# A change to a kernel

A Trainium2 kernel in raw Bass. Each change is traced through the code before it is run; then its result is given, and at the end why.

## The inputs

From the reference program:

~~~python
kernel_name = 'mk_lm_tower_d2_tok_ids512_r4_0f3d0c'
~~~

The reference program's inputs, by name, type and shape:

~~~text
x: int32 [4, 512]
L0_tok_emb_table: float32 [16, 89]
L0_tok_proj_w: float32 [528, 39]
L0_tok_proj_b: float32 [39]
L0_attn_W_q: float32 [8, 128, 64]
L0_attn_W_k: float32 [8, 128, 64]
L0_attn_W_v: float32 [8, 128, 64]
L0_attn_W_o: float32 [8, 64, 128]
L0_ffn_router_w: float32 [128, 4]
L0_ffn_router_b: float32 [4]
L0_ffn_enc_w1: float32 [4, 128, 256]
L0_ffn_enc_b1: float32 [4, 256]
L0_ffn_enc_w2: float32 [4, 256, 256]
L0_ffn_enc_b2: float32 [4, 256]
L0_ffn_enc_g: float32 [4, 256]
L0_ffn_enc_beta: float32 [4, 256]
L0_ffn_attn_in_w: float32 [4, 256, 768]
L0_ffn_attn_in_b: float32 [4, 768]
L0_ffn_attn_out_w: float32 [4, 256, 256]
L0_ffn_attn_out_b: float32 [4, 256]
L0_ffn_lstm_wi_f: float32 [4, 256, 1024]
L0_ffn_lstm_wh_f: float32 [4, 256, 1024]
L0_ffn_lstm_b_f: float32 [4, 1024]
L0_ffn_lstm_wi_b: float32 [4, 256, 1024]
L0_ffn_lstm_wh_b: float32 [4, 256, 1024]
L0_ffn_lstm_b_b: float32 [4, 1024]
L0_ffn_sig_w1: float32 [4, 512, 256]
L0_ffn_sig_b1: float32 [4, 256]
L0_ffn_sig_w2: float32 [4, 256, 256]
L0_ffn_sig_b2: float32 [4, 256]
L0_ffn_tan_w1: float32 [4, 512, 256]
L0_ffn_tan_b1: float32 [4, 256]
L0_ffn_tan_w2: float32 [4, 256, 256]
L0_ffn_tan_b2: float32 [4, 256]
L0_ffn_dec_w1: float32 [4, 256, 256]
L0_ffn_dec_b1: float32 [4, 256]
L0_ffn_dec_w2: float32 [4, 256, 128]
L0_ffn_dec_b2: float32 [4, 128]
L0_ffn_dec_g: float32 [4, 128]
L0_ffn_dec_beta: float32 [4, 128]
L1_attn_A_log: float32 [64]
L1_attn_B_mat: float32 [64, 128]
L1_attn_C_mat: float32 [128, 64]
L1_attn_D_vec: float32 [128]
L1_attn_dt_w: float32 [1, 128]
L1_attn_dt_b: float32 [1]
L1_attn_gamma: float32 [128]
L1_attn_beta: float32 [128]
L1_ffn_W1: float32 [128, 128]
L1_ffn_b1: float32 [128]
L1_ffn_W2: float32 [128, 128]
L1_ffn_b2: float32 [128]
~~~

## The kernel

This version passes the check below. Parts that the changes do not touch are left out, as marked.

~~~python
import concourse.bass as bass
from concourse import mybir
# ... lines 3 to 8 stand in the diff
ACT = mybir.ActivationFunctionType
AX = mybir.AxisListType
P = 128
B, S, D = 4, 512, 128
TOK = B * S
TILES = TOK // P
BT = S // P
EPS = 1e-5
VOCAB, D_EMB = 16, 89
# ... lines 18 to 21 left out
BF = B * N_FRAMES
AH, ADK = 8, 64
E, DM, NH, DH = 4, 256, 16, 16
KH = DM // P
G4 = 4 * DM
NST = 64
def columns(*widths):
    at, out = 0, {}
# ... lines 30 to 34 left out
ATT, ATT_W = columns(("aow", KH * DM), ("wi", 2 * KH * G4))
# ... lines 36 to 38 left out
BLOCKS = G4 // P
# ... lines 40 to 60 left out
class Core:
    def __init__(self, nc, ctx):
        self.nc, self.ctx = nc, ctx
        self.bank = [ctx.enter_context(nc.psum_tensor(f"bank{i}", [P, 512], F32)) for i in range(8)]
# ... lines 65 to 69 left out
    def sb(self, ctx, name, shape, dt=F32):
        return ctx.enter_context(self.nc.sbuf_tensor(name, shape, dt))
    def sems(self, tag, names):
        made = [self.stage.enter_context(self.nc.semaphore(f"{tag}_{n}")) for n in names.split()]
        self.made += made
        return made
    def run(self, stage, d):
        self.made = []
# ... lines 78 to 80 left out
def embed(core, d):
    nc = core.nc
    half = BF // 2 * VOCAB
    with ExitStack() as ctx:
# ... lines 85 to 102 left out
        loaded, zeroed, placed, cast, hot, dft_done, squared, summed, mag_ready, enc_done, enc_ready, h_done, h_kept = \
# ... lines 104 to 214 left out
def causal_attention(core, d):
    nc, bank = core.nc, core.bank
    PAIRS_IN = AH // 2
# ... lines 218 to 222 left out
    with ExitStack() as ctx:
# ... lines 224 to 230 left out
        pT = core.sb(ctx, "apT", [P, 2, 5, S])
        negmax = core.sb(ctx, "anegmax", [P, 2, BT, 2])
# ... lines 233 to 253 left out
        with nc.Block() as block:
# ... lines 255 to 420 left out
            def _(act):
# ... lines 422 to 425 left out
                def exponent(u):
                    pair, qt = divmod(u, BT)
                    for head in range(2):
                        act.wait_ge(maxed, 2 * u + head + 1)
                        if pair >= 2 and head == 0:
                            act.wait_ge(turned, 5 * (pair - 1))
                        nc.scalar.activation(p[:, pair % 2, head, qt, 0:width(qt)],
                                             bank[SCORE_BANKS[u % 2][head]][:, 0:width(qt)], ACT.Exp,
                                             bias=negmax[:, pair % 2, qt, head:head + 1],
                                             accum_out=total[:, pair % 2, qt, head:head + 1]).then_inc(exped, 1)
# ... lines 436 to 441 left out
                def keep_values(pair):
                    b, n = divmod(pair, PAIRS_IN)
                    act.wait_ge(valued, pair + 1)
                    nc.scalar.activation(qT[:, n, b * S:(b + 1) * S], bank[6][:], ACT.Copy).then_inc(out_kept, 1)
# ... lines 446 to 463 left out
def router(core, d):
    nc = core.nc
    with ExitStack() as ctx:
# ... lines 467 to 474 left out
        loaded, logits_mm, step, shifted_ready, ex_ready = core.sems("ro", "loaded mm step shifted ex")
        with nc.Block() as block:
# ... lines 477 to 488 left out
            def _(dve):
# ... lines 490 to 493 left out
                nc.vector.tensor_tensor(logit[:], core.bank[0][:, 0:TILES * E].rearrange("p (t e) -> p t e", e=E),
                                        rb[:].unsqueeze(1).broadcast_to([P, TILES, E]), ALU.add).then_inc(step, 1)
                dve.wait_ge(step, 1)
                nc.vector.tensor_reduce(top[:], logit[:], AX.X, ALU.max).then_inc(step, 1)
                dve.wait_ge(step, 2)
                nc.vector.tensor_tensor(shifted[:], logit[:], wide(top[:]), ALU.subtract).then_inc(shifted_ready, 1)
                dve.wait_ge(ex_ready, 1)
                nc.vector.tensor_reduce(total[:], ex[:], AX.X, ALU.add).then_inc(step, 1)
# ... lines 502 to 506 left out
            def _(act):
                act.wait_ge(shifted_ready, 1)
                nc.scalar.activation(ex[:], shifted[:], ACT.Exp).then_inc(ex_ready, 1)
def experts_encode(core, d):
    nc, bank = core.nc, core.bank
    with ExitStack() as ctx:
        steps = E * B
        w = core.sb(ctx, "ew", [P, 2, ENC_W])
        cols = core.sb(ctx, "ecols", [P, 2, COLS_W])
        rows = core.sb(ctx, "erows", [P, 2, 2, 2, DM])
        qbs = core.sb(ctx, "eqbs", [P, 2, KH])
        h1 = core.sb(ctx, "eh1", [P, 2, KH, S])
        h2 = core.sb(ctx, "eh2", [P, 2, BT, DM])
# ... lines 520 to 527 stand in the diff
        var = core.sb(ctx, "evar", [P, BT])
        std = core.sb(ctx, "estd", [P, BT])
        rstd = core.sb(ctx, "erstd", [P, BT])
        (qbs_done, h1_mm, h1_kept, h2_mm, h2_kept, stats_done, mv_done, var_done, std_done, rstd_done, normed,
         hn_turned, hT_kept, qk_mm, q_kept, k_kept, v_mm, v_kept) = core.sems(
# ... lines 533 to 539 stand in the diff
            width = {"ew1": DM, "ew2": DM, "qkv": 3 * DM}[name]
            at = ENC[name] + part * width + lo
            return w[:, s // B % 2, at:at + n]
        def col(s, name, part):
            return cols[:, s // B % 2, COLS[name] + part:COLS[name] + part + 1]
# ... lines 545 to 548 left out
        with nc.Block() as block:
            @block.sync
            def _(sp):
                def load_expert(e):
                    half = e % 2
                    for lo, hi, signal in ((0, ENC["ew2"], ew1_in), (ENC["ew2"], ENC["qkv"], ew2_in),
                                           (ENC["qkv"], ENC_W, qkv_in)):
                        sp.dma_start(w[:, half, lo:hi], d["w_encode"][e, :, lo:hi]).then_inc(signal[half], 16)
                        if lo == 0:
                            sp.dma_start(cols[:, half], d["cols"][e]).then_inc(vectors_in[half], 16)
                            for n, name in enumerate(("eb2", "vb")):
                                for twice in range(2):
# ... lines 561 to 589 stand in the diff
                def encode1(b):
# ... lines 591 to 619 left out
                def project(b, side):
# ... lines 621 to 654 left out
            def _(dve):
                def norm(b):
                    if b % B == 0:
                        half = b // B % 2
                        dve.wait_ge(vectors_in[half], 5 * 16 * (b // B // 2 + 1))
                        nc.vector.tensor_scalar(qbs[:, half], cols[:, half, COLS["qb"]:COLS["qb"] + KH],
                                                float(DH) ** -0.5, None, ALU.mult).then_inc(qbs_done, 1)
                    for pair in range(2):
                        dve.wait_ge(h2_mm, 2 * b + pair + 1)
                        nc.vector.tensor_tensor(h2[:, b % 2, 2 * pair:2 * pair + 2],
                                                bank[2 + pair][:].rearrange("p (t n) -> p t n", t=2), rows[:, b // B % 2, 0],
# ... lines 666 to 676 left out
                    dve.wait_ge(rstd_done, b + 1)
# ... lines 678 to 708 stand in the diff
                        dve.wait_ge(v_mm, 2 * b + pair + 1)
                        nc.vector.tensor_tensor(
                            vx[:, b % 2, 2 * pair:2 * pair + 2, :, 0:DH].rearrange("p t h r -> p (t h) r"),
# ... lines 712 to 720 stand in the diff
                    if b % B == 0:
# ... lines 722 to 725 left out
                                             ).then_inc(h1_kept, 1)
# ... lines 727 to 742 stand in the diff
                    if b < steps - 1:
                        relu(b + 1)
                    act.wait_ge(hn_turned, b + 1)
# ... lines 746 to 754 stand in the diff
                        act.wait_ge(qbs_done, b // B + 1)
# ... lines 756 to 768 stand in the diff
    nc, bank = core.nc, core.bank
    core.lstm = core.ctx.enter_context(ExitStack())
    core.wh = core.sb(core.lstm, "wh", [P, 2 * E * KH * G4])
    (wh_in,) = core.sems("ba", "whin")
# ... lines 773 to 785 stand in the diff
        on = core.xn[:, 0:BT * NH * DH // D].rearrange("p t d -> p (t d)").rearrange(
            "p (t h r) -> p t h r", t=BT, h=NH)
# ... lines 788 to 819 stand in the diff
            return bank[(2, 3, 4, 7)[n] if slab == SLABS - 1 else 7]
        def project_bank(slab, n):
            return bank[(4, 7)[n] if slab == SLABS - 1 else 7]
# ... lines 823 to 834 stand in the diff
                def load_out_weights(e):
                    sp.dma_start(w[:, 0:ATT["wi"]], d["w_attend"][e, :, 0:ATT["wi"]]).then_inc(out_w_in, 16)
                def load_in_weights(e, way):
                    lo, hi = (ATT["wi"] + (way + n) * KH * G4 for n in range(2))
                    sp.dma_start(w[:, lo:hi], d["w_attend"][e, :, lo:hi]).then_inc(wi_in[way], 16)
                def load_columns(e):
                    sp.dma_start(cols[:], d["cols"][e]).then_inc(cols_in, 16)
                def store_products(slab, way):
# ... lines 843 to 919 stand in the diff
                                                pT[:, h % RING, kt], start=kt == 0, stop=kt == BT - 1)
                    last.then_inc(valued, 1)
                def turn_values(slab, qt):
                    if qt == 0:
                        pe.wait_ge(o_kept, 4 * (slab + 1))
                        if slab > 0:
                            pe.wait_ge(z_kept, NH * slab)
                    elif slab < SLABS - 1:
                        pe.wait_ge(on_done, BT * slab + qt)
                    for g in range(4):
                        last = nc.tensor.transpose(turn_bank(slab, qt)[:, g * P:(g + 1) * P],
                                                   o[:, g, qt * P:(qt + 1) * P], core.ident[:])
                    last.then_inc(o_turned, 1)
                def turn_divided(slab, k):
                    pe.wait_ge(on_done, BT * (slab + 1))
                    if k > 0 and slab < SLABS - 1:
                        pe.wait_ge(oT_kept, KH * slab + k)
                    for qt in range(BT):
                        last = nc.tensor.transpose(turn_bank(slab, k)[:, qt * P:(qt + 1) * P],
                                                   on[:, qt, k * NH // KH:(k + 1) * NH // KH].rearrange("p h r -> p (h r)"),
                                                   core.ident[:])
                    last.then_inc(on_turned, 1)
                def project(slab, m):
# ... lines 943 to 952 left out
                    last.then_inc(a_mm, 1)
                def product(slab, n, k):
                    way, block = divmod(n, BLOCKS)
                    if k == 0:
                        held = len(LATE_BANKS) if slab == SLABS - 1 else 1
                        if n == 0:
                            pe.wait_ge(a_kept, KH * (slab + 1))
                        elif n >= held:
# ... lines 961 to 964 left out
                    last = nc.tensor.matmul(product_bank(slab, n)[:], w[:, at:at + P], aT[:, k], start=k == 0,
# ... lines 966 to 1013 stand in the diff
                    turn_divided(SLABS - 1, k)
                for m in range(KH):
                    project(SLABS - 1, m)
                for n in range(NH):
                    for k in range(KH):
                        product(SLABS - 1, n, k)
# ... lines 1020 to 1030 stand in the diff
                    if qt == 0 and slab > 0:
                        dve.wait_ge(on_turned, KH * slab)
                        dve.wait_ge(on_done, BT * slab)
                    nc.vector.reciprocal(inv[:, qt], heads[:, :, DH]).then_inc(inverted, 1)
                    dve.wait_ge(inverted, BT * slab + qt + 1)
                    nc.vector.tensor_tensor(on[:, qt], heads[:, :, 0:DH],
                                            inv[:, qt].unsqueeze(2).broadcast_to([P, NH, DH]), ALU.mult).then_inc(on_done, 1)
                def keep_product(slab, n):
                    way, block = divmod(n, BLOCKS)
                    dve.wait_ge(z_mm, NH * slab + n + 1)
                    if n == 0 and slab % B == 0:
                        dve.wait_ge(cols_in, 16 * (slab // B + 1))
                    if block == 0 and slab > 0:
                        dve.wait_ge(z_stored[way], 16 * slab)
# ... lines 1045 to 1073 stand in the diff
                    divide(SLABS - 1, qt)
                for n in range(NH):
                    keep_product(SLABS - 1, n)
# ... lines 1077 to 1085 stand in the diff
                    pool.wait_ge(part1, j + 1)
                    if j > 0:
                        pool.wait_ge(part3, j)
                    nc.gpsimd.tensor_tensor(rest[:], negated, parts[0], ALU.subtract).then_inc(rested, 1)
                    pool.wait_ge(rested, j + 1)
# ... lines 1091 to 1110 stand in the diff
                        act.wait_ge(o_turned, g)
                    nc.scalar.activation(o[:, g % 4], bank[6][:], ACT.Copy).then_inc(o_kept, 1)
                def keep_divided(slab, k):
                    act.wait_ge(on_turned, KH * slab + k + 1)
                    if k == 0 and slab > 0:
                        act.wait_ge(a_mm, KH * slab)
                    nc.scalar.activation(oT[:, k], turn_bank(slab, k)[:], ACT.Copy).then_inc(oT_kept, 1)
                def keep_projected(slab, m):
                    act.wait_ge(a_mm, KH * slab + m + 1)
                    if m == 0 and slab > 0:
                        act.wait_ge(z_mm, NH * slab)
                    if m == 0 and slab % B == 0:
# ... lines 1123 to 1147 stand in the diff
                for m in range(KH):
                    keep_projected(SLABS - 1, m)
CHAINS = ((0, 0), (1, 0), (0, 1), (1, 1))
PARTS = 3
QUARTERS = 4
# ... lines 1153 to 1156 left out
HS_STEPS = 32
TURN = 2 * HS_STEPS
def recurrence(core, d):
    nc, bank = core.nc, core.bank
    chains = len(CHAINS)
    pairs = E // 2
    with ExitStack() as ctx:
        region = core.wh
        parts = core.sb(ctx, "lparts", [P, 2, pairs, KH, PARTS, 2, QUARTERS, 256], BF16)
# ... lines 1166 to 1170 left out
        half = core.sb(ctx, "lhalf", [P, chains, 2, BLOCKS, ROWS_OF_8])
# ... lines 1172 to 1188 left out
        def four(name):
            return core.sems("ls", " ".join(f"{name}{x}" for x in range(chains)))
        (made, turned, paired, summed, gated, multiplied, celled, tanhed, stated, rest1, ready, placed) = (
            four(n) for n in ("made", "turned", "paired", "summed", "gated", "multiplied", "celled", "tanhed", "stated", "rest1",
                              "ready", "placed"))
        zx_in = [core.sems("ls", "zxin00 zxin01"), core.sems("ls", "zxin10 zxin11")]
        hs_out = [core.sems("ls", "hsout00 hsout01"), core.sems("ls", "hsout10 hsout11")]
        part1, rested, part2, part3 = core.sems("ls", "part1 rested part2 part3")
        def load_zx(sp, way, c, buf):
            first = c * ZX_STEPS if way == 0 else c * -ZX_STEPS + (S - ZX_STEPS)
# ... lines 1199 to 1201 left out
        def store_hs(sp, way, c, buf):
            first = c * HS_STEPS if way == 0 else c * -HS_STEPS + (S - HS_STEPS)
# ... lines 1204 to 1206 left out
        def piece(i):
            return region[:, i * 2048:(i + 1) * 2048]
        def part(i, n):
# ... lines 1210 to 1253 left out
        with nc.Block() as block:
# ... lines 1255 to 1271 left out
            def _(dve):
# ... lines 1273 to 1276 left out
                def sum_pairs(x, t):
                    dve.wait_ge(placed[x], t + 1)
                    dve.wait_ge(turned[x], t + 1)
                    rows = tz[:, x].rearrange("p (n m r) -> p m n r", n=BLOCKS, r=ROWS_OF_8)
# ... lines 1281 to 1384 left out
def experts_after(core, d):
    nc, bank = core.nc, core.bank
    STEPS = E * B
    Y_BANK = 2
    HALVES = B // 2
    IN, OWN, OUT = range(3)
    TURN_BANKS = {IN: (4, 5, 3, 4), OUT: (7, 6, 0, 1)}
    DT_BANKS, U_BANKS = (6, 0), (7, 1)
    STATE_BANKS = (5, 2, 3, 4)
# ... lines 1394 to 1396 left out
        rows = core.sb(ctx, "crows", [P, 2, 3 * D])
# ... lines 1398 to 1903 left out
def pack(x, **w):
# ... lines 1905 to 1912 left out
    def rows(a):
# ... lines 1914 to 1957 left out
    wh = n.stack([permute_gates(spread(ff["lstm_wh_" + c])) for c in "fb"])
    wh = wh.reshape(2, E // 2, 2, KH, P, BLOCKS, 4, 32)
# ... lines 1960 to 1973 left out
def build(nc, d):
# ... lines 1975 to 1981 stand in the diff
            core.run(phase, d)
# ... lines 1983 to 2005 left out
~~~

## The check

Each version is built for the chip and then run in the instruction-level simulator with its race detector on. The run must end, and the outputs must be finite and agree with the reference within bounds. A version can fail by a data race, a semaphore race, a deadlock, NaN or inf, wrong values, a read of memory that it has not written, or a refusal by the build. The simulator fills memory that was never written with NaN and refuses most reads of bytes that still belong to an earlier tile. The race detector takes semaphore waits and drains, with what follows from them, as order. Queue order serves between TensorE's matmuls and transposes, except in the row-tile case below; on another engine it does not order a compute instruction's write after an earlier compute instruction's read, whatever the distance. It also counts as data races, when nothing orders them, two engines on one PSUM bank and 32-partition quadrant, reads included; two matmuls from different row tiles of one tiling mode into one bank and quadrant; and two Pool instructions in which different Q7 cores both read or both write the same 16 partitions, the cores being counted from each operand's start partition. A wait on an engine's compute instruction covers its earlier compute instructions. Most reads of SBUF or PSUM bytes last written under another tensor's name are refused, padding included.

## Change 1, to the kernel above

~~~diff
--- before.py
+++ after.py
@@ -3,6 +3,7 @@
 from contextlib import ExitStack
 import numpy as np
 F32 = mybir.dt.float32
+F32R = mybir.dt.float32r
 BF16 = mybir.dt.bfloat16
 I32 = mybir.dt.int32
 ALU = mybir.AluOpType
@@ -520,8 +521,8 @@
         hn = core.sb(ctx, "ehn", [P, 2, BT, DM])
         hT = core.sb(ctx, "ehT", [P, 2, KH, S])
         qk = core.sb(ctx, "eqk", [P, 2, KH, S])
-        rest = core.sb(ctx, "erest", [P, 2, KH, S])
-        parts = core.sb(ctx, "eparts", [P, 2, 2, 3, KH, S], BF16)
+        high = core.sb(ctx, "ehigh", [P, 2, 2, KH, S], F32R)
+        low = core.sb(ctx, "elow", [P, 2, 2, KH, S])
         vx = core.sb(ctx, "evx", [P, 2, BT, NH, DH + 1])
         stats = core.sb(ctx, "estats", [P, BT, 6])
         mv = core.sb(ctx, "emv", [P, BT, 2])
@@ -533,7 +534,7 @@
             "ee", "qbs h1mm h1kept h2mm h2kept stats mv var std rstd normed hnturned hTkept qkmm qkept kkept "
                   "vmm vkept")
         ew1_in, ew2_in, qkv_in, vectors_in = (core.sems("ee", f"{n}0 {n}1") for n in ("ew1", "ew2", "qkv", "vec"))
-        part1, part2, part3, rested = (core.sems("ee", f"{n}q {n}k") for n in ("p1", "p2", "p3", "rest"))
+        high_done, low_done = (core.sems("ee", f"{n}q {n}k") for n in ("high", "low"))
         qk_out = [core.sems("ee", "qout0 qout1"), core.sems("ee", "kout0 kout1")]
         vx_out = core.sems("ee", "vout0 vout1")
         def weight(s, name, part, lo, n):
@@ -561,29 +562,29 @@
                                     sp.dma_start(rows[:, half, n, twice], d["rows"][e, ROWS[name]:ROWS[name] + DM]
                                                  .partition_broadcast(P)).then_inc(vectors_in[half], 16)
                 def store_part(b, side, part):
-                    sp.wait_ge((part1, part2, part3)[part][side], b + 1)
-                    sp.dma_start(d["qk"][b, side, part].rearrange("(c p) n -> p c n", p=P),
-                                 parts[:, b % 2, side, part]).then_inc(qk_out[side][b % 2], 16)
-                def store_later_parts(b):
+                    sp.wait_ge((high_done, low_done)[part][side], b + 1)
+                    src = high[:, b % 2, side].bitcast(F32) if part == 0 else low[:, b % 2, side]
+                    sp.dma_start(d["qk"][b, side, part].rearrange("(c p) n -> p c n", p=P), src
+                                 ).then_inc(qk_out[side][b % 2], 16)
+                def store_low_parts(b):
                     for side in (1, 0):
-                        for part in (1, 2):
-                            store_part(b, side, part)
+                        store_part(b, side, 1)
                 load_expert(0)
                 load_expert(1)
                 for b in range(steps):
                     for side in (1, 0):
                         store_part(b, side, 0)
                     if b > 0:
-                        store_later_parts(b - 1)
+                        store_low_parts(b - 1)
                     sp.wait_ge(v_kept, 2 * b + 2)
                     sp.dma_start(d["vx"][b], vx[:, b % 2].rearrange("p t h r -> p (t h r)")
                                  ).then_inc(vx_out[b % 2], 16)
                     if b % B == B - 1 and b // B + 2 < E:
                         load_expert(b // B + 2)
-                store_later_parts(steps - 1)
+                store_low_parts(steps - 1)
                 for parity in range(2):
                     for side in range(2):
-                        sp.wait_ge(qk_out[side][parity], steps // 2 * 48)
+                        sp.wait_ge(qk_out[side][parity], steps // 2 * 32)
                     sp.wait_ge(vx_out[parity], steps // 2 * 16)
             @block.tensor
             def _(pe):
@@ -678,31 +679,22 @@
                     for t in range(BT):
                         nc.vector.tensor_scalar(hn[:, b % 2, t], h2[:, b % 2, t], mv[:, t, 0:1], rstd[:, t:t + 1],
                                                 ALU.subtract, ALU.mult).then_inc(normed, 1)
-                def leave_rest(b, side):
-                    dve.wait_ge(part1[side], b + 1)
-                    if b > 0:
-                        dve.wait_ge(part3[side], b)
-                    nc.vector.tensor_tensor(rest[:, side], qk[:, side], parts[:, b % 2, side, 0], ALU.subtract
-                                            ).then_inc(rested[side], 1)
-                def last_parts(b):
-                    for side in (1, 0):
-                        dve.wait_ge(part2[side], b + 1)
-                        nc.vector.tensor_tensor(parts[:, b % 2, side, 2], rest[:, side], parts[:, b % 2, side, 1],
-                                                ALU.subtract).then_inc(part3[side], 1)
+                def low_part(b, side):
+                    dve.wait_ge(high_done[side], b + 1)
+                    nc.vector.tensor_tensor(low[:, b % 2, side], qk[:, side], high[:, b % 2, side].bitcast(F32), ALU.subtract
+                                            ).then_inc(low_done[side], 1)
                 norm(0)
                 for b in range(steps):
                     for c in range(KH):
                         dve.wait_ge(qk_mm, 4 * b + c + 1)
                         if b > 0:
-                            dve.wait_ge(rested[1], b)
+                            dve.wait_ge(low_done[1], b)
                         nc.vector.tensor_scalar(qk[:, 1, c], bank[6 + c][:], col(b, "kb", c), None,
                                                 ALU.add).then_inc(k_kept, 1)
-                    if b > 0:
-                        last_parts(b - 1)
                     if b < steps - 1:
                         norm(b + 1)
                     else:
-                        leave_rest(b, 1)
+                        low_part(b, 1)
                     if b >= 2:
                         dve.wait_ge(vx_out[b % 2], b // 2 * 16)
                     for pair in range(2):
@@ -712,9 +704,8 @@
                             bank[4 + pair][:].rearrange("p (t r) -> p t r", r=DH),
                             rows[:, b // B % 2, 1].rearrange("p t (h r) -> p (t h) r", r=DH), ALU.add).then_inc(v_kept, 1)
                     if b < steps - 1:
-                        leave_rest(b, 1)
-                    leave_rest(b, 0)
-                last_parts(steps - 1)
+                        low_part(b, 1)
+                    low_part(b, 0)
             @block.scalar
             def _(act):
                 def relu(b):
@@ -727,16 +718,11 @@
                 def root(b):
                     act.wait_ge(var_done, b + 1)
                     nc.scalar.activation(std[:], var[:], ACT.Sqrt).then_inc(std_done, 1)
-                def first_part(b, side):
+                def high_part(b, side):
                     act.wait_ge((q_kept, k_kept)[side], 2 * b + 2)
                     if b >= 2:
-                        act.wait_ge(qk_out[side][b % 2], b // 2 * 48)
-                    nc.scalar.activation(parts[:, b % 2, side, 0], qk[:, side], ACT.Copy).then_inc(part1[side], 1)
-                def second_parts(b):
-                    for side in (1, 0):
-                        act.wait_ge(rested[side], b + 1)
-                        nc.scalar.activation(parts[:, b % 2, side, 1], rest[:, side], ACT.Copy
-                                             ).then_inc(part2[side], 1)
+                        act.wait_ge(qk_out[side][b % 2], b // 2 * 32)
+                    nc.scalar.activation(high[:, b % 2, side], qk[:, side], ACT.Copy).then_inc(high_done[side], 1)
                 relu(0)
                 root(0)
                 for b in range(steps):
@@ -746,9 +732,7 @@
                     for k in range(KH):
                         nc.scalar.activation(hT[:, b % 2, k], bank[4 + k][:], ACT.Identity, scale=col(b, "eg", k),
                                              bias=col(b, "ebeta", k)).then_inc(hT_kept, 1)
-                    if b > 0:
-                        second_parts(b - 1)
-                    first_part(b, 1)
+                    high_part(b, 1)
                     if b < steps - 1:
                         root(b + 1)
                     if b % B == 0:
@@ -756,13 +740,14 @@
                     for c in range(KH):
                         act.wait_ge(qk_mm, 4 * b + KH + c + 1)
                         if b > 0:
-                            act.wait_ge(rested[0], b)
+                            act.wait_ge(low_done[0], b)
                         nc.scalar.activation(qk[:, 0, c], bank[6 + c][:], ACT.Identity, scale=float(DH) ** -0.5,
                                              bias=qbs[:, b // B % 2, c:c + 1]).then_inc(q_kept, 1)
-                    first_part(b, 0)
-                second_parts(steps - 1)
-PAIRS = ((0, 0), (0, 1), (0, 2), (1, 0), (1, 1), (2, 0))
-KROWS = len(PAIRS) * DH
+                    high_part(b, 0)
+HALF = P // 2
+HIGH_ROWS, MAX_ROWS, LOW_ROWS = 2 * DH, 3, DH
+SCORE_ROWS = HIGH_ROWS + MAX_ROWS + LOW_ROWS
+STAGED = 4
 RING = 8
 ZX_STEPS = 16
 def experts_attend(core, d):
@@ -773,13 +758,14 @@
     with ExitStack() as ctx:
         w = core.sb(ctx, "bw", [P, ATT_W])
         cols = core.sb(ctx, "bcols", [P, COLS_W])
-        qp = core.sb(ctx, "bqp", [KROWS + 3, NH, S], BF16)
-        kp = core.sb(ctx, "bkp", [KROWS + 3, NH, S], BF16)
+        qp = core.sb(ctx, "bqp", [P, NH // 2, S], F32R)
+        kp = core.sb(ctx, "bkp", [P, NH // 2, S], F32R)
+        staged = core.sb(ctx, "bstaged", [P, STAGED, 2, S])
         vx = core.sb(ctx, "bvx", [P, 2, BT, NH, DH + 1])
         pT = core.wh[:].rearrange("p (r t s) -> p r t s", r=RING, t=BT)
-        negmax = core.sb(ctx, "bnegmax", [P, NH, BT])
-        maxparts = core.sb(ctx, "bmaxparts", [P, 2, BT, 3], BF16)
-        rest = core.sb(ctx, "brest", [P, BT])
+        negmax = core.sb(ctx, "bnegmax", [P, NH // 2, 2, BT])
+        maxparts = core.sb(ctx, "bmaxparts", [P, 2, BT, P], BF16)
+        rest = core.sb(ctx, "brest", [P, 2, BT])
         ident16 = core.sb(ctx, "bident", [P, P], BF16)
         o = core.sb(ctx, "bo", [P, 4, S])
         inv = core.sb(ctx, "binv", [P, BT, NH])
@@ -788,32 +774,27 @@
         oT = core.xT[:, 0:KH * S].rearrange("p (k n) -> p k n", k=KH)
         aT = core.xT[:, KH * S:2 * KH * S].rearrange("p (k n) -> p k n", k=KH)
         zs = core.sb(ctx, "bzs", [P, 2, S // ZX_STEPS, BLOCKS, ZX_STEPS])
-        (zeroed, scored, maxed, part1, part2, part3, rested, rows_mm, rows_kept, scored_t, exped, valued,
+        (blank, copied, zeroed, scored, maxed, part1, part2, part3, rested, rows_mm, rows_kept, scored_t, exped, valued,
          o_kept, o_turned, inverted, on_done, on_turned, oT_kept, a_mm, a_kept, z_mm, z_kept) = core.sems(
-            "ba", "zeroed scored maxed part1 part2 part3 rested rowsmm rowskept scoredt exped valued okept "
+            "ba", "blank copied zeroed scored maxed part1 part2 part3 rested rowsmm rowskept scoredt exped valued okept "
                   "oturned inverted on onturned oTkept amm akept zmm zkept")
-        qk_in = core.sems("ba", "qkin0 qkin1")
+        staged_in = core.sems("ba", "stagedin0 stagedin1")
         vx_in = core.sems("ba", "vxin0 vxin1")
         z_stored = core.sems("ba", "zstored0 zstored1")
         out_w_in, cols_in = core.sems("ba", "outw cols")
         wi_in = core.sems("ba", "wi0 wi1")
         SLABS = E * B
-        HEADS = SLABS * NH
-        HEADS_IN = 2 * len(PAIRS) * 16
-        TURN_AT, PRODUCTS_AT = 6, 11
-        PRODUCTS_IN_STEP = (1, 2, 1, 2, 1, 2, 1, 2, 1, 2, 1)
-        LAST_STEP = HEADS + 6
+        STEPS = NH // 2
+        PAIRS = SLABS * STEPS
+        LAST_STEP = PAIRS + 3
+        TURN_AT, PIECES_IN_STEP = 3, 3
+        PIECES_IN = 2 * 2 * 3 * 16
+        COPY_AHEAD = 5
         LATE_BANKS = (7, 5, 0, 1)
-        def products_of(j):
-            at = (j - PRODUCTS_AT) % NH
-            slab = (j - PRODUCTS_AT) // NH - 1
-            if slab < 0 or at >= len(PRODUCTS_IN_STEP):
-                return slab, 0, 0
-            first = sum(PRODUCTS_IN_STEP[:at])
-            return slab, first, first + PRODUCTS_IN_STEP[at]
-        def turned_in(j):
-            slab = (j - TURN_AT) // NH - 1
-            return (slab, (j - TURN_AT) % NH) if 0 <= slab < SLABS - 1 else (slab, -1)
+        def earlier(j, place):
+            slab = (j - TURN_AT) // STEPS - 1
+            piece = (j - TURN_AT) % STEPS * PIECES_IN_STEP + place
+            return slab, piece if 0 <= slab < SLABS - 1 else -1
         def product_bank(slab, n):
             return bank[LATE_BANKS[n % len(LATE_BANKS)] if slab == SLABS - 1 else 7]
         def turn_bank(slab, n):
@@ -823,12 +804,16 @@
         with nc.Block() as block:
             @block.sync
             def _(sp):
-                def load_heads(slab, half):
-                    heads = slice(half * NH // 2, (half + 1) * NH // 2)
-                    for side, dst in ((0, qp), (1, kp)):
-                        for n, pair in enumerate(PAIRS):
-                            src = d["qk"][slab, side, pair[side]].rearrange("(h r) n -> r h n", r=DH)
-                            sp.dma_start(dst[n * DH:(n + 1) * DH, heads], src[:, heads]).then_inc(qk_in[half], 16)
+                def load_pairs(quarter):
+                    slab, first = divmod(2 * quarter, STEPS)
+                    for side, rows in ((0, ((0, 0), (0, DH), (1, HIGH_ROWS + MAX_ROWS))),
+                                       (1, ((0, 0), (1, DH), (0, HIGH_ROWS + MAX_ROWS)))):
+                        for part, at in rows:
+                            src = d["qk"][slab, side, part].rearrange("(p two r) n -> two r p n", two=2, r=DH)
+                            for half in range(2):
+                                lo = half * HALF + at
+                                sp.dma_start(staged[lo:lo + DH, quarter % 2 * 2:quarter % 2 * 2 + 2, side],
+                                             src[half][:, first:first + 2]).then_inc(staged_in[quarter % 2], 16)
                 def load_values(slab):
                     sp.dma_start(vx[:, slab % 2].rearrange("p t h r -> p (t h r)"), d["vx"][slab]
                                  ).then_inc(vx_in[slab % 2], 16)
@@ -843,77 +828,87 @@
                     sp.wait_ge(z_kept, NH * slab + BLOCKS * (way + 1))
                     sp.dma_start(d["zx"][way, slab // B, slab % B], zs[:, way].rearrange("p c n t -> p (c n t)")
                                  ).then_inc(z_stored[way], 16)
-                load_heads(0, 0)
+                sp.wait_ge(blank, 2)
+                for quarter in range(2):
+                    load_pairs(quarter)
                 load_values(0)
-                load_heads(0, 1)
                 load_out_weights(0)
                 load_columns(0)
                 for way in range(2):
                     load_in_weights(0, way)
-                for slab in range(SLABS + 1):
-                    if 0 < slab < SLABS:
-                        sp.wait_ge(scored_t, BT * NH * slab)
-                        load_heads(slab, 1)
-                    if slab >= 2:
-                        store_products(slab - 2, 1)
-                        if (slab - 2) % B == B - 1 and slab < SLABS:
-                            sp.wait_ge(z_mm, NH * (slab - 1))
-                            load_in_weights((slab - 1) // B, 1)
-                            load_columns((slab - 1) // B)
-                    if slab < SLABS - 1:
-                        if slab > 0:
-                            sp.wait_ge(valued, NH * slab)
-                        load_values(slab + 1)
-                        sp.wait_ge(scored_t, BT * NH * slab + BT * NH // 2)
-                        load_heads(slab + 1, 0)
-                    if slab > 0:
-                        if slab == SLABS:
-                            sp.wait_ge(valued, NH * SLABS)
-                            sp.dma_start(core.wh[:], d["wh"]).then_inc(wh_in, 16)
-                        if slab % B == 0 and slab < SLABS:
-                            sp.wait_ge(a_mm, KH * slab)
-                            load_out_weights(slab // B)
-                        store_products(slab - 1, 0)
-                        if slab % B == 0 and slab < SLABS:
-                            sp.wait_ge(z_mm, NH * (slab - 1) + BLOCKS)
-                            load_in_weights(slab // B, 0)
-                store_products(SLABS - 1, 1)
+                for quarter in range(2, 4):
+                    sp.wait_ge(copied, 4 * (quarter - 1))
+                    load_pairs(quarter)
+                for j in range(PAIRS + 1):
+                    slab, at = divmod(j, STEPS)
+                    quarter = j // 2 + 4
+                    if j % 2 == 0 and 2 * quarter < PAIRS:
+                        sp.wait_ge(copied, 4 * (quarter - 1))
+                        load_pairs(quarter)
+                    if at == 1 and slab >= 2:
+                        store_products(slab - 2, 0)
+                        if (slab - 2) % B == B - 1:
+                            sp.wait_ge(z_mm, NH * (slab - 2) + BLOCKS)
+                            load_in_weights((slab - 1) // B, 0)
+                    if at == 3:
+                        if slab < SLABS - 1:
+                            if slab > 0:
+                                sp.wait_ge(valued, NH * slab)
+                            load_values(slab + 1)
+                        if slab >= 2:
+                            store_products(slab - 2, 1)
+                            if (slab - 2) % B == B - 1:
+                                sp.wait_ge(z_mm, NH * (slab - 1))
+                                load_in_weights((slab - 1) // B, 1)
+                                load_columns((slab - 1) // B)
+                    if at == 6 and slab >= 1 and slab % B == 0:
+                        sp.wait_ge(a_mm, KH * slab)
+                        load_out_weights(slab // B)
+                store_products(SLABS - 2, 0)
+                sp.wait_ge(valued, NH * SLABS)
+                sp.dma_start(core.wh[:], d["wh"]).then_inc(wh_in, 16)
+                store_products(SLABS - 2, 1)
+                for way in range(2):
+                    store_products(SLABS - 1, way)
                 for way in range(2):
                     sp.wait_ge(z_stored[way], 16 * SLABS)
                 sp.wait_ge(wh_in, 16)
             @block.tensor
             def _(pe):
                 def score(j, qt):
-                    h = j % NH
-                    if qt == 0 and h % (NH // 2) == 0:
-                        pe.wait_ge(qk_in[h // (NH // 2)], HEADS_IN * (j // NH + 1))
-                    if BT * j + qt >= 2:
-                        pe.wait_ge(maxed, BT * j + qt - 1)
-                    nc.tensor.matmul(bank[qt % 2][:], qp[0:KROWS, h, qt * P:(qt + 1) * P], kp[0:KROWS, h],
-                                     start=True, stop=True).then_inc(scored, 1)
+                    if qt == 0:
+                        pe.wait_ge(copied, 2 * (j + 1))
+                    if BT * j + qt > 0:
+                        pe.wait_ge(maxed, 2 * (BT * j + qt))
+                    for half in range(2):
+                        rows = slice(half * HALF, half * HALF + SCORE_ROWS)
+                        nc.tensor.matmul(bank[half][:], qp[rows, j % STEPS, qt * P:(qt + 1) * P], kp[rows, j % STEPS],
+                                         start=True, stop=True).then_inc(scored, 1)
                 def turn_maxima(j):
                     pe.wait_ge(part3, j + 1)
                     if j > 0:
-                        pe.wait_ge(rows_kept, j)
+                        pe.wait_ge(rows_kept, 2 * j)
                     for qt in range(BT):
-                        last = nc.tensor.matmul(bank[5][KROWS:KROWS + 3, qt * P:(qt + 1) * P],
-                                                maxparts[:, j % 2, qt], ident16[:], start=True, stop=True)
+                        last = nc.tensor.matmul(bank[5][:, qt * P:(qt + 1) * P], maxparts[:, j % 2, qt], ident16[:],
+                                                start=True, stop=True)
                     last.then_inc(rows_mm, 1)
                 def score_t(j, kt):
-                    h, n = j % NH, BT * j + kt
+                    n = 2 * (BT * j + kt)
                     if kt == 0:
-                        pe.wait_ge(rows_kept, j + 1)
-                    if n >= 3:
-                        pe.wait_ge(exped, n - 2)
-                    nc.tensor.matmul(bank[2 + n % 3][:], kp[:, h, kt * P:(kt + 1) * P], qp[:, h], start=True,
-                                     stop=True).then_inc(scored_t, 1)
+                        pe.wait_ge(rows_kept, 2 * (j + 1))
+                    if n >= 2:
+                        pe.wait_ge(exped, n - 1)
+                    for half in range(2):
+                        rows = slice(half * HALF, half * HALF + SCORE_ROWS)
+                        nc.tensor.matmul(bank[2 + (n + half) % 3][:], kp[rows, j % STEPS, kt * P:(kt + 1) * P],
+                                         qp[rows, j % STEPS], start=True, stop=True).then_inc(scored_t, 1)
                 def values(g, kt):
                     slab = g // 4
                     if kt == 0 and g % 4 == 0:
                         pe.wait_ge(vx_in[slab % 2], 16 * (slab // 2 + 1))
                     if kt == 0 and g > 0:
                         pe.wait_ge(o_kept, g)
-                    pe.wait_ge(exped, BT * (4 * g + 3) + kt + 1)
+                    pe.wait_ge(exped, 2 * (BT * (2 * g + 1) + kt + 1))
                     for c in range(4):
                         h = 4 * g + c
                         last = nc.tensor.matmul(bank[6][32 * c:32 * c + DH + 1, :], vx[:, slab % 2, kt, h % NH],
@@ -966,48 +961,46 @@
                                             stop=k == KH - 1)
                     if k == KH - 1:
                         last.then_inc(z_mm, 1)
+                def piece_of_earlier(j, place):
+                    slab, piece = earlier(j, place)
+                    if piece < 0:
+                        return
+                    if piece < BT:
+                        turn_values(slab, piece)
+                    elif piece < BT + KH:
+                        turn_divided(slab, piece - BT)
+                    elif piece < BT + 2 * KH:
+                        project(slab, piece - BT - KH)
+                    else:
+                        for k in range(KH):
+                            product(slab, piece - BT - 2 * KH, k)
                 pe.wait_ge(zeroed, 3)
                 for j in range(LAST_STEP):
-                    slab, at = turned_in(j)
-                    made, first, end = products_of(j)
-                    if j < HEADS:
+                    if j < PAIRS:
                         score(j, 0)
+                    if 2 <= j < PAIRS + 2:
+                        score_t(j - 2, 2)
+                    piece_of_earlier(j, 0)
+                    if j < PAIRS:
                         score(j, 1)
-                    if 2 <= j < HEADS + 2:
-                        for kt in range(3):
-                            score_t(j - 2, kt)
-                    if at == 1:
-                        turn_values(slab, 1)
-                    elif at == 2:
-                        turn_values(slab, 3)
-                    elif at == 3:
-                        turn_divided(slab, 0)
-                    elif at == 4:
-                        project(slab, 0)
-                    elif end > first:
-                        for k in range(KH):
-                            product(made, first, k)
-                    if j < HEADS:
+                    if 2 <= j < PAIRS + 2:
+                        score_t(j - 2, 3)
+                    if 1 <= j < PAIRS + 1:
+                        turn_maxima(j - 1)
+                    piece_of_earlier(j, 1)
+                    if j < PAIRS:
                         score(j, 2)
-                    if 2 <= j < HEADS + 2:
-                        score_t(j - 2, 3)
-                    if j < HEADS:
+                    if 1 <= j < PAIRS + 1:
+                        score_t(j - 1, 0)
+                    if j >= 3:
+                        for kt in (0, 1) if j % 2 == 1 else (2, 3):
+                            if j >= 3 + kt // 2:
+                                values((j - 3 - kt // 2) // 2, kt)
+                    if j < PAIRS:
                         score(j, 3)
-                    if 1 <= j < HEADS + 1:
-                        turn_maxima(j - 1)
-                    if j >= 6:
-                        values((j - 6) // 4, (j - 6) % 4)
-                    if at == 0:
-                        turn_values(slab, 0)
-                    elif at == 1:
-                        turn_values(slab, 2)
-                    elif at == 3:
-                        turn_divided(slab, 1)
-                    elif at == 4:
-                        project(slab, 1)
-                    elif end > first + 1:
-                        for k in range(KH):
-                            product(made, end - 1, k)
+                    if 1 <= j < PAIRS + 1:
+                        score_t(j - 1, 1)
+                    piece_of_earlier(j, 2)
                 for qt in range(BT):
                     turn_values(SLABS - 1, qt)
                 for k in range(KH):
@@ -1020,11 +1013,12 @@
             @block.vector
             def _(dve):
                 def largest(j, qt):
-                    dve.wait_ge(scored, BT * j + qt + 1)
-                    if j >= NH and qt == 0:
-                        dve.wait_ge(part3, j - NH + 1)
-                    nc.vector.tensor_reduce(negmax[:, j % NH, qt:qt + 1], bank[qt % 2][:], AX.X, ALU.max,
-                                            negate=True).then_inc(maxed, 1)
+                    for half in range(2):
+                        dve.wait_ge(scored, 2 * (BT * j + qt) + half + 1)
+                        if j >= STEPS and qt == 0 and half == 0:
+                            dve.wait_ge(part3, j - STEPS + 1)
+                        nc.vector.tensor_reduce(negmax[:, j % STEPS, half, qt:qt + 1], bank[half][:], AX.X, ALU.max,
+                                                negate=True).then_inc(maxed, 1)
                 def divide(slab, qt):
                     heads = turn_bank(slab, qt)[:].rearrange("p (h r) -> p h r", r=32)
                     dve.wait_ge(o_turned, BT * slab + qt + 1)
@@ -1045,29 +1039,28 @@
                     nc.vector.tensor_scalar(zs[:, way, :, block],
                                             product_bank(slab, n)[:].rearrange("p (c t) -> p c t", t=ZX_STEPS),
                                             cols[:, COLS["lb"] + n:COLS["lb"] + n + 1], None, ALU.add).then_inc(z_kept, 1)
-                nc.vector.memset(kp[KROWS:KROWS + 3], 1.0).then_inc(zeroed, 1)
+                def piece_of_earlier(j, place):
+                    slab, piece = earlier(j, place)
+                    if 0 <= piece < BT:
+                        divide(slab, piece)
+                    elif piece >= BT + 2 * KH:
+                        keep_product(slab, piece - BT - 2 * KH)
+                nc.vector.memset(staged[:, :, 0], 0.0).then_inc(blank, 1)
                 nc.vector.tensor_copy(ident16[:], core.ident[:]).then_inc(zeroed, 1)
                 nc.vector.memset(bank[6][:], 0.0).then_inc(zeroed, 1)
+                nc.vector.memset(maxparts[:], 0.0).then_inc(zeroed, 1)
                 for j in range(LAST_STEP + 1):
-                    slab, at = turned_in(j)
-                    earlier, first_before, end_before = products_of(j - 1)
-                    made, first, end = products_of(j)
-                    if end_before > first_before + 1:
-                        keep_product(earlier, end_before - 1)
-                    if at == 1:
-                        divide(slab, 0)
-                    elif at == 2:
-                        divide(slab, 2)
-                    if j < HEADS:
+                    if j > 0:
+                        piece_of_earlier(j - 1, 2)
+                    if j < PAIRS:
                         largest(j, 0)
+                    if j < LAST_STEP:
+                        piece_of_earlier(j, 0)
+                    if j < PAIRS:
                         largest(j, 1)
-                    if end > first:
-                        keep_product(made, first)
-                    if at == 1:
-                        divide(slab, 1)
-                    elif at == 2:
-                        divide(slab, 3)
-                    if j < HEADS:
+                    if j < LAST_STEP:
+                        piece_of_earlier(j, 1)
+                    if j < PAIRS:
                         largest(j, 2)
                         largest(j, 3)
                 for qt in range(BT):
@@ -1077,9 +1070,10 @@
             @block.gpsimd
             def _(pool):
                 def split(j):
-                    negated = negmax[:, j % NH]
-                    parts = [maxparts[:, j % 2, :, n] for n in range(3)]
-                    pool.wait_ge(maxed, BT * (j + 1))
+                    negated = negmax[:, j % STEPS]
+                    columns_of = maxparts[:, j % 2].rearrange("p t (h c) -> p h t c", h=2)
+                    parts = [columns_of[:, :, :, HIGH_ROWS + n] for n in range(MAX_ROWS)]
+                    pool.wait_ge(maxed, 2 * BT * (j + 1))
                     if j >= 2:
                         pool.wait_ge(rows_mm, j - 1)
                     nc.gpsimd.tensor_copy(parts[0], negated).then_inc(part1, 1)
@@ -1091,20 +1085,35 @@
                     nc.gpsimd.tensor_copy(parts[1], rest[:]).then_inc(part2, 1)
                     pool.wait_ge(part2, j + 1)
                     nc.gpsimd.tensor_tensor(parts[2], rest[:], parts[1], ALU.subtract).then_inc(part3, 1)
-                for j in range(HEADS):
+                def copy_pair(j):
+                    quarter = j // 2
+                    pool.wait_ge(staged_in[quarter % 2], PIECES_IN * (quarter // 2 + 1))
+                    if j >= STEPS:
+                        pool.wait_ge(scored_t, 2 * BT * (j - STEPS + 1))
+                    for side, to in ((0, qp), (1, kp)):
+                        nc.gpsimd.tensor_copy(to[:, j % STEPS], staged[:, j % STAGED, side]).then_inc(copied, 1)
+                nc.gpsimd.memset(staged[:, :, 1], 1.0).then_inc(blank, 1)
+                for j in range(COPY_AHEAD):
+                    copy_pair(j)
+                pool.wait_ge(zeroed, 3)
+                for j in range(PAIRS):
                     split(j)
+                    if j + COPY_AHEAD < PAIRS:
+                        copy_pair(j + COPY_AHEAD)
             @block.scalar
             def _(act):
                 def keep_rows(j):
                     act.wait_ge(rows_mm, j + 1)
-                    nc.scalar.activation(qp[KROWS:KROWS + 3, j % NH], bank[5][KROWS:KROWS + 3, :], ACT.Copy
-                                         ).then_inc(rows_kept, 1)
-                def exponent(j, kt):
-                    n = BT * j + kt
-                    act.wait_ge(scored_t, n + 1)
-                    if j >= RING:
-                        act.wait_ge(valued, (j - RING) // 4 * 4 + kt + 1)
-                    nc.scalar.activation(pT[:, j % RING, kt], bank[2 + n % 3][:], ACT.Exp).then_inc(exped, 1)
+                    for half in range(2):
+                        rows = slice(half * HALF + HIGH_ROWS, half * HALF + HIGH_ROWS + MAX_ROWS)
+                        nc.scalar.activation(qp[rows, j % STEPS], bank[5][rows, :], ACT.Copy).then_inc(rows_kept, 1)
+                def exponents(j, kt):
+                    for half in range(2):
+                        n, h = 2 * (BT * j + kt) + half, 2 * j + half
+                        act.wait_ge(scored_t, n + 1)
+                        if h >= RING:
+                            act.wait_ge(valued, (h - RING) // 4 * 4 + kt + 1)
+                        nc.scalar.activation(pT[:, h % RING, kt], bank[2 + n % 3][:], ACT.Exp).then_inc(exped, 1)
                 def keep_values(g):
                     act.wait_ge(valued, 4 * (g + 1))
                     if g % 4 == 0 and g > 0:
@@ -1123,25 +1132,27 @@
                         act.wait_ge(cols_in, 16 * (slab // B + 1))
                     nc.scalar.activation(aT[:, m], project_bank(slab, m)[:], ACT.Identity,
                                          bias=cols[:, COLS["aob"] + m:COLS["aob"] + m + 1]).then_inc(a_kept, 1)
+                def piece_of_earlier(j, place):
+                    slab, piece = earlier(j, place)
+                    if BT <= piece < BT + KH:
+                        keep_divided(slab, piece - BT)
+                    elif BT + KH <= piece < BT + 2 * KH:
+                        keep_projected(slab, piece - BT - KH)
                 for j in range(LAST_STEP):
-                    slab, at = turned_in(j)
-                    if j >= 10 and j % 4 == 2:
-                        keep_values((j - 10) // 4)
-                    if at == 4:
-                        keep_divided(slab, 1)
-                    elif at == 5:
-                        keep_projected(slab, 1)
-                    if 2 <= j < HEADS + 2:
-                        for kt in range(3):
-                            exponent(j - 2, kt)
-                    if at == 3:
-                        keep_divided(slab, 0)
-                    elif at == 4:
-                        keep_projected(slab, 0)
-                    if 2 <= j < HEADS + 2:
-                        exponent(j - 2, 3)
-                    if 1 <= j < HEADS + 1:
+                    if j >= 5 and j % 2 == 1:
+                        keep_values((j - 5) // 2)
+                    if 2 <= j < PAIRS + 2:
+                        exponents(j - 2, 2)
+                    piece_of_earlier(j, 0)
+                    if 2 <= j < PAIRS + 2:
+                        exponents(j - 2, 3)
+                    if 1 <= j < PAIRS + 1:
                         keep_rows(j - 1)
+                    piece_of_earlier(j, 1)
+                    if 1 <= j < PAIRS + 1:
+                        exponents(j - 1, 0)
+                        exponents(j - 1, 1)
+                    piece_of_earlier(j, 2)
                 keep_values(SLABS * 4 - 1)
                 for k in range(KH):
                     keep_divided(SLABS - 1, k)
@@ -1975,7 +1986,7 @@
     with ExitStack() as ctx:
         core = Core(nc, ctx)
         d["zx"] = nc.dram_tensor("zx", (2, E, B, P, S * BLOCKS), F32, kind="Internal").ap()
-        d["qk"] = nc.dram_tensor("qk", (E * B + 1, 2, 3, DM, S), BF16, kind="Internal").ap()
+        d["qk"] = nc.dram_tensor("qk", (E * B, 2, 2, DM, S), F32, kind="Internal").ap()
         d["vx"] = nc.dram_tensor("vx", (E * B, P, BT * NH * (DH + 1)), F32, kind="Internal").ap()
         d["hs"] = nc.dram_tensor("hs", (2, KH, E, B, P, S), F32, kind="Internal").ap()
         for phase in PHASES:
~~~

### Trace

1. The diff, in order.
 - Header: adds `F32R`.
 - Encode buffers: `rest` and `parts` (BF16) give way to `high` (F32R) and `low` (F32). The four part semaphore pairs become `high_done` and `low_done`.
 - Encode SP: two stores per side; `qk_out` targets go from 48 to 32 per visit.
 - Encode DVE and ACT: `low_part` and `high_part` replace the three-part split.
 - Attend buffers: `qp` and `kp` become F32R with two heads per slot (partition halves 0 and 64). `staged` is new, and `maxparts` is widened to 128 columns.
 - Attend SP: quarter loads, with stores and weight loads re-timed.
 - Attend PE, DVE, ACT: pair steps with `piece_of_earlier`, on banks 0-7.
 - Attend Pool: `copy_pair` is added and `split` reshaped.
 - Build: `qk` becomes (E*B, 2, 2, DM, S) F32.

2. Encode. Could `high[:, b%2]` be rewritten early? `high_part` waits `qk_out >= b//2*32`, and each b issues two DMAs of 16 per side, so b=2 waits 32, which is both stores of b=0. The low store itself waited for `low_done`, so DVE's read of `high` is covered. `low_part(b)` waits `high_done >= b+1`, which follows that same wait, so the old `low` has left. `qk` is rewritten only after `low_done[side] >= b`, which follows both readers. At the tail, 8 visits of 32 match `steps // 2 * 32`.

3. Encode deadlock. At iteration b SP stores the high parts of b, then the low parts of b-1. ACT's `high_part(b)` needs the low store of b-2, which SP issues in iteration b-1. DVE reaches `low_part(b-1, 0)` before iteration b. No cycle appears.

4. Space. Encode loses 8192+24576 bytes and gains 16384+16384, so it is level. Attend gains 16384 (`staged`), 2000 (`maxparts`) and 16. Printed attend tensors plus `wh` come to about 186 KB, `xn` and `xT` to some 16 KB more, against 208 KiB usable by the Trainium skill's SBUF page. The remaining persistent tensors are in left-out lines, so the total cannot be closed.

5. Who writes `qp` and `kp` first? DVE zeroes `staged[:, :, 0]` and Pool fills `staged[:, :, 1]` with 1.0. SP waits `blank >= 2`, the only total, before any load. DMAs fill rows 0:16, 16:32 and 35:51 in each half. `copy_pair` moves all 128 partitions, so rows 32:35 hold 0 on the q side and 1 on the k side. The products are qh·kh, qh·kl and ql·kh, and the max rows add 0 in `score`. The source rearrange gives [16, 2, 512] on both ends, F32 to F32, so no cast is asked of the SP queue; encode stores `high` through a bitcast for the same purpose.

6. Staging counts. Twelve DMAs of 16 make 192 = `PIECES_IN`. Quarter q uses slots q%2*2 and the next one, matching `j % STAGED`. Reload of quarter 4 waits `copied >= 12`, that is pairs 0 to 5, which includes quarter 2. `copy_pair(8)` waits `scored_t >= 8`, all of pair 0's transposed scores, which followed `rows_kept` and the earlier scores.

7. Score banks. `bank[half]` always takes the same row tile. `score` waits `maxed >= 2*(BT*j+qt)`, so both earlier reductions are over. For `score_t`, n=0 uses banks 2,3; n=2 uses 4,2; n=4 uses 3,4. Bank 2 at index 3 changes row tile, but `exped >= 1` means ACT has read index 0, hence that matmul completed. At n=4, `exped >= 3` covers indices 1 and 2. Could `scored` be met by the wrong half's increment? The TensorE page states that matmuls complete in program order even when packed in row tiles, so each count names its matmul.

8. Max rows. `split(j)` writes columns 32..34 and 96..98 of `maxparts[:, j%2]` after `zeroed >= 3`, and for j>=2 after `rows_mm >= j-1`. Shapes are [P,2,4] throughout. The full-array matmul fills bank 5; ACT copies partitions 32:35 and 96:99 into the same partitions of `qp`. Two increments match `rows_kept >= 2*(j+1)` and `2*j`. The values are bf16 pieces, so narrowing to F32R should keep them. `score(j)` finished reading before, through `maxed`.

9. Exponents and values. `values(0,0)` runs at PE step 3 and needs pair 1, kt 0, which PE issued at step 2. kt 2,3 run at step 4. The last group, 63, runs at steps 129 and 130, within `LAST_STEP` 131. ACT's slot reuse for h=8 waits `valued >= kt+1`, the group-0 reader. `keep_values(0)` comes at ACT step 5, as `values(1,0)` does on PE, and it needs only `valued >= 4` from step 4.

10. Pieces. For slab 0, j=11..18 give 24 pieces: 4 turns, 2 divided turns, 2 projections, 16 products. `turn_values(0,1)` waits `on_done >= 1`; DVE does that divide between `largest(11,0)` and `largest(11,1)`, and PE has already issued `score(11,1)`. Place 2 on DVE falls at the start of j+1, before `largest(j+1,0)`, whose score does not depend on it. For the last non-final slab, j=130 place 2 is n=15, taken by DVE at j=131. `keep_values(4)` at ACT step 13 waits for turns issued by PE step 12. The waits inside `project` and part of `product` are left out.

11. SP progress. At j=17 it waits `z_kept >= 8`, met at PE step 16. At j=19 it waits 16, met by DVE iteration 19. Pool needs quarter 13 (loaded at SP j=18) only for pair 26 after `split(21)`. Expert 1: out weights at SP j=38 after project step 37, way 0 at 41, way 1 and columns at 43, used from step 45. `keep_product(slab, 0)` at DVE iteration 8·slab+14 needs the store at SP 8·slab+9. The loop stores slabs 0..13 and the tail stores 14 and 15. `wh` is overwritten after `valued >= 256`. No cycle is found.

12. Final slab. Banks 2-4 are rewritten after `o_kept`, which ACT raises behind all its exponents. Bank 5 follows ACT's `keep_rows` through `a_kept`; banks 0 and 1 follow DVE through `on_done`.

13. Weighing. No printed line yields a race, deadlock or unwritten read. The riskiest access is bank 2 changing row tile in `score_t`, closed by `pe.wait_ge(exped, n - 1)`. What stays open is the unseen SBUF total, and float32r operands in 64-row tiles, on which the Trainium skill does not state a restriction. A pass is forecast, with a build refusal next in likelihood.

Verdict before the run: it passes the check (chance of passing: 70 in 100).

### Result

The version passed the check. It also gave the right result on a Trainium2 chip.

## Why change 1 passed

A near version failed with a semaphore race:

~~~text
SemaphoreRace: SP (I-5241) waits for semaphore $189 ba_zeroed >= 2, which can be met by Pool (I-16037) (incremented it to 1), DVE (I-13031) (incremented it to 2) and also by DVE (I-13031) (incremented it to 2), DVE (I-13032) (incremented it to 3), DVE (I-13033) (incremented it to 4), DVE (I-13034) (incremented it to 5): on hardware the wait may pass after either.
~~~

From that version to this one (the hunks that bear on the fault; one other is left out):

~~~diff
--- before.py
+++ after.py
@@ -775,7 +775,7 @@
         aT = core.xT[:, KH * S:2 * KH * S].rearrange("p (k n) -> p k n", k=KH)
         zs = core.sb(ctx, "bzs", [P, 2, S // ZX_STEPS, BLOCKS, ZX_STEPS])
-        (copied, zeroed, scored, maxed, part1, part2, part3, rested, rows_mm, rows_kept, scored_t, exped, valued,
+        (blank, copied, zeroed, scored, maxed, part1, part2, part3, rested, rows_mm, rows_kept, scored_t, exped, valued,
          o_kept, o_turned, inverted, on_done, on_turned, oT_kept, a_mm, a_kept, z_mm, z_kept) = core.sems(
-            "ba", "copied zeroed scored maxed part1 part2 part3 rested rowsmm rowskept scoredt exped valued okept "
+            "ba", "blank copied zeroed scored maxed part1 part2 part3 rested rowsmm rowskept scoredt exped valued okept "
                   "oturned inverted on onturned oTkept amm akept zmm zkept")
         staged_in = core.sems("ba", "stagedin0 stagedin1")
@@ -829,5 +829,5 @@
                     sp.dma_start(d["zx"][way, slab // B, slab % B], zs[:, way].rearrange("p c n t -> p (c n t)")
                                  ).then_inc(z_stored[way], 16)
-                sp.wait_ge(zeroed, 2)
+                sp.wait_ge(blank, 2)
                 for quarter in range(2):
                     load_pairs(quarter)
@@ -1046,5 +1046,5 @@
                     elif piece >= BT + 2 * KH:
                         keep_product(slab, piece - BT - 2 * KH)
-                nc.vector.memset(staged[:, :, 0], 0.0).then_inc(zeroed, 1)
+                nc.vector.memset(staged[:, :, 0], 0.0).then_inc(blank, 1)
                 nc.vector.tensor_copy(ident16[:], core.ident[:]).then_inc(zeroed, 1)
                 nc.vector.memset(bank[6][:], 0.0).then_inc(zeroed, 1)
@@ -1093,8 +1093,8 @@
                     for side, to in ((0, qp), (1, kp)):
                         nc.gpsimd.tensor_copy(to[:, j % STEPS], staged[:, j % STAGED, side]).then_inc(copied, 1)
-                nc.gpsimd.memset(staged[:, :, 1], 1.0).then_inc(zeroed, 1)
+                nc.gpsimd.memset(staged[:, :, 1], 1.0).then_inc(blank, 1)
                 for j in range(COPY_AHEAD):
                     copy_pair(j)
-                pool.wait_ge(zeroed, 5)
+                pool.wait_ge(zeroed, 3)
                 for j in range(PAIRS):
                     split(j)
~~~

The easiest place to break is the start of `staged`. DVE writes `nc.vector.memset(staged[:, :, 0], 0.0)` and Pool writes `nc.gpsimd.memset(staged[:, :, 1], 1.0)`, and SP then loads pieces over rows of both. SP must know that both memsets, on two unordered engines, have finished.

In this version each memset increments `blank` once and nothing else does, so `sp.wait_ge(blank, 2)` can pass only after both.

In the near version those increments went to `zeroed`, which DVE also raised from its copy to `ident16` and its memsets of `bank[6]` and `maxparts`: four DVE increments and one from Pool. SP waited for 2 of 5. The message says the wait can be met by Pool I-16037 with DVE I-13031, and also by the DVE increments I-13031 to I-13034. I-13031 is likely the `staged` memset; the message does not name its operand. Two DVE increments could therefore release SP while Pool's memset was still running, and that memset could then overwrite loaded key rows with 1.0 (not run).

The deciding rule is the message's: a wait may not be satisfiable by different sets of increments, as it is here, where every increment is 1 and one that it did not count is ordered neither after the wait nor after the increments it counted. Pool's wait for all five was exact in count; the partial wait that the message names was ambiguous.

The trace in hindsight. The forecast was right. Step 5 decided it: both memsets, then "SP waits `blank >= 2`, the only total, before any load". Step 13 ranked bank 2 in `score_t` as riskier, yet step 5 had closed the real place.

Step 4 rested on left-out tensors, and step 10 left the waits inside `project` and part of `product` open. Step 8's "should keep them" on narrowing to F32R was a guess. The result settles these for this build: space, the float32r operands in 64-row tiles and the values pass, and the chip's output was right.

To carry over. When a wait must cover initial writes by two engines, count every increment of its semaphore on each engine: if one engine alone can reach the awaited value by increments ordered neither after the wait nor after the counted ones, the wait does not cover the other, and a semaphore holding only those writes does.
